# Convolution layers with two attention blocks over a batch of images

A Trainium2 kernel in Tile, and a series of changes to it. Each change is traced through the code, then its result is given.

`fast_kernel` keeps images, weights and intermediates in SBUF: constants in the `const` pool, eleven rotating `work` tiles of 4 KiB per partition, and four `ring` tiles for streamed weights. For each of the `B = 8` images it issues `cv1`, two rounds of `conv3`, `qkv`, `attention` and `cv2m`, and `cv2`, while pieces of the neighbouring image's work are issued in between by `pump`. TensorE accumulates in PSUM tiles of the `big`, `acc` and `mm` tags, ScalarE applies the activations, and VectorE does most of the elementwise work. The tensor, vector, scalar and sync engines are wrapped in `InOrder`, which records manual dependencies between instructions, and data dependencies between engines come from the tiles that instructions read and write. The attention omits the softmax maximum and accumulates its sums and reciprocals into `rng`, from which the end of `fast_kernel` derives `flag`.

## The inputs

The reference program's inputs, by name, type and shape:

~~~text
x: float32 [8, 512, 32, 32]
L0_conv_cv1_w: float32 [512, 512, 1, 1]
L0_conv_cv1_bn: float32 [4, 512]
L0_conv_cv2_w: float32 [512, 1024, 1, 1]
L0_conv_cv2_bn: float32 [4, 512]
L0_conv_m_cv1_w: float32 [2, 256, 256, 3, 3]
L0_conv_m_cv1_bn: float32 [2, 4, 256]
L0_conv_m_qkv_w: float32 [2, 768, 256, 1, 1]
L0_conv_m_rw: float32 [2, 1, 4, 64, 1, 32]
L0_conv_m_rh: float32 [2, 1, 4, 64, 32, 1]
L0_conv_m_cv2_w: float32 [2, 256, 256, 1, 1]
L0_conv_m_cv2_bn: float32 [2, 4, 256]
L1_conv_dw_w: float32 [512, 1, 3, 3]
L1_conv_dw_b: float32 [512]
L1_conv_bn1_g: float32 [512]
L1_conv_bn1_b: float32 [512]
L1_conv_bn1_m: float32 [512]
L1_conv_bn1_v: float32 [512]
L1_conv_pw_w: float32 [512, 512, 1, 1]
L1_conv_pw_b: float32 [512]
L1_conv_bn2_g: float32 [512]
L1_conv_bn2_b: float32 [512]
L1_conv_bn2_m: float32 [512]
L1_conv_bn2_v: float32 [512]
~~~

## The kernel

This version passes the check below. Parts that the changes do not touch are left out, as marked.

~~~python
from contextlib import ExitStack
import concourse.bass as bass
import concourse.tile as tile
from concourse import mybir
from concourse._compat import with_exitstack
from concourse.masks import make_identity
F32 = mybir.dt.float32
AF = mybir.ActivationFunctionType
ALU = mybir.AluOpType
AX = mybir.AxisListType
P = 128
B, C, F = 8, 512, 32
HW = F * F
KC = C // P
C2 = 256
HEADS, HD = 4, 64
GROUP = 16
NBN = 24
BN0, BN1, BN2, BN3, BN4, BN5 = 0, 4, 8, 12, 16, 20
V_BN, V_AB, V_DW, V_RW, V_RH = 0, 96, 104, 140, 268
V_N = 396
LIMIT = 1e20
PITCH = F // 4 + 1
NWORK = 11
NRING = 4
class InOrder:
    def __init__(self, tc, engine):
        self.tc, self.engine, self.last = tc, engine, None
    def __getattr__(self, name):
        method = getattr(self.engine, name)
        def call(*args, **kwargs):
            made = method(*args, **kwargs)
            if self.last is not None:
# ... lines 34 to 36 left out
                self.tc.add_manual_dep(made.ins, self.last, how, reason="in_order")
# ... lines 38 to 40 left out
class Engines:
    def __init__(self, tc):
        nc = tc.nc
        self.tensor, self.vector = InOrder(tc, nc.tensor), InOrder(tc, nc.vector)
        self.scalar, self.sync = InOrder(tc, nc.scalar), InOrder(tc, nc.sync)
        self.gpsimd = nc.gpsimd
@with_exitstack
def fast_kernel(
# ... lines 49 to 61 left out
):
    nc = Engines(tc)
    const = ctx.enter_context(tc.tile_pool(name="const", bufs=1))
    workp = ctx.enter_context(tc.tile_pool(name="work", bufs=NWORK))
    ringp = ctx.enter_context(tc.tile_pool(name="ring", bufs=NRING))
    dram = ctx.enter_context(tc.tile_pool(name="dram", bufs=1, space=bass.MemoryType.DRAM))
    small = ctx.enter_context(tc.tile_pool(name="small", bufs=4))
    ps_big = ctx.enter_context(tc.tile_pool(name="ps_big", bufs=2, space=bass.MemoryType.PSUM))
    ps_acc = ctx.enter_context(tc.tile_pool(name="ps_acc", bufs=3, space=bass.MemoryType.PSUM))
    ps_mm = ctx.enter_context(tc.tile_pool(name="ps_mm", bufs=1, space=bass.MemoryType.PSUM))
    def const_tile(shape, name):
        return const.tile(shape, F32, tag=name, name=name)
    def work_tile(name):
        return workp.tile([P, HW], F32, tag="work", name=name)
    def big_tile(name):
        return ps_big.tile([P, 2, 512], F32, tag="big", name=name)
    def bank_tile(name):
        return ps_acc.tile([P, 512], F32, tag="acc", name=name)
    pt = [const_tile([P, HW], f"pt{c}") for c in range(KC)]
    x_all = const_tile([P, KC, HW], "xt")
    xt = [x_all[:, c, :] for c in range(KC)]
    h_all = const_tile([P, KC, HW], "ht")
    ht = [h_all[:, c, :] for c in range(KC)]
    def load_chunk(dst, b, c):
        nc.sync.dma_start(dst[c], x[b, c * P : (c + 1) * P, :])
    def load(dst, b):
        for c in range(KC):
            load_chunk(dst, b, c)
# ... lines 90 to 104 left out
    u_dram = [
        [dram.tile([P, 2, 4, 2, P], F32, tag=f"u{l}_{i}", name=f"u{l}") for i in range(6)]
        for l in range(2)
    ]
    raw = [[t.rearrange("p a b -> p (a b)")[:, : 6 * C2] for t in (qy, kr, vt)]]
    spare = h_all.rearrange("p a b -> p (a b)")
    raw.append([spare[:, i * 6 * C2 : (i + 1) * 6 * C2] for i in range(2)])
    raw[1].append(x_all.rearrange("p a b -> p (a b)")[:, : 6 * C2])
    def load_raw(l, dy):
        nc.sync.dma_start(raw[l][dy], wm1[:, l, 3 * dy : 3 * dy + 3])
    for dy in range(3):
        load_raw(0, dy)
    ones = const_tile([P, 32], "ones")
    nc.gpsimd.memset(ones, 1.0)
    rng = const_tile([P, B * 2 * HEADS], "rng")
    rng_used = [0]
    mhalf = const_tile([P, NBN], "mhalf")
    nc.gpsimd.memset(mhalf, -0.5)
    for t in yp:
        nc.gpsimd.memset(t, 0.0)
    bn = v_sb[:, V_BN : V_BN + 4 * NBN].rearrange("p (f n) -> p f n", n=NBN)
    sc = const_tile([P, NBN], "sc")
    bi = const_tile([P, NBN], "bi")
    nc.vector.tensor_scalar(sc[:, :BN4], bn[:, 3, :BN4], 1e-3, None, ALU.add)
    nc.vector.tensor_scalar(sc[:, BN4:], bn[:, 3, BN4:], 1e-5, None, ALU.add)
    nc.gpsimd.tensor_tensor(sc, sc, mhalf, ALU.pow)
    nc.vector.tensor_tensor(sc, sc, bn[:, 0, :], ALU.mult)
    nc.vector.tensor_tensor(bi, bn[:, 2, :], sc, ALU.mult)
    nc.vector.tensor_tensor(bi, bn[:, 1, :], bi, ALU.subtract)
    ab = const_tile([P, 8], "ab")
    nc.vector.tensor_tensor(ab, v_sb[:, V_AB : V_AB + 8], sc[:, BN4:], ALU.mult)
    nc.vector.tensor_tensor(bi[:, BN4:], bi[:, BN4:], ab, ALU.add)
# ... lines 137 to 140 left out
    rh = v_sb[:, V_RH : V_RH + 4 * F].rearrange("p (l m h) -> p l m h", l=2, h=F)
    def act(o, i, func, n):
        nc.scalar.activation(o, i, func, bias=bi[:, n : n + 1], scale=sc[:, n : n + 1])
    def img(ap):
        return ap.rearrange("p (h w) -> p h w", w=F)
    def flat(ps):
        return ps.rearrange("p n f -> p (n f)")
    def by_phase(ap):
        return ap.rearrange("p (h t r) -> p r h t", t=F // 4, r=4)
    def phases(ap):
        return ap.rearrange("p (r h t) -> p r h t", h=F, t=F // 4)
    def rows(ap):
        return ap.rearrange("p (q t) -> p q t", t=F // 4)
# ... lines 154 to 157 left out
    def pump(bg, n=1):
        for _ in range(min(n, len(bg))):
            piece = bg.pop(0)
            if piece is None:
                return
            piece()
    def flush(bg):
        while bg:
            pump(bg, len(bg))
    PAIRS = ((1, 2), (3, 4), (0, 5))
    def transform_weights(l):
        tt, stt = nc.vector.tensor_tensor, nc.vector.scalar_tensor_tensor
        planes = {}
        def halves(t):
            return kc2(t[:, : 2 * C2]), kc2(t[:, 2 * C2 :])
        def along_rows(j, dy):
            g = [kc2(raw[l][dy][:, 2 * C2 * t : 2 * C2 * (t + 1)]) for t in range(3)]
            t = planes[j, dy] = work_tile("uplane")
            p, q = halves(t)
            if j == 2:
                nc.scalar.mul(p, g[0], 1.5)
                nc.scalar.mul(q, g[2], 6.0)
                return
            a, _ = halves(work_tile("wtmp"))
            if j == 0:
                tt(a, g[0], g[2], ALU.add)
# ... lines 184 to 189 left out
        def store(j, c, t):
            for m in range(2):
                src = t.rearrange("p (i m x) -> p i m x", i=2, m=2)[:, :, m]
                dst = u_dram[l][2 * j + m][:, :, c].rearrange("p i k o -> p i (k o)")
                nc.sync.dma_start(dst, src)
        def inner_rows(j):
            t = work_tile("ucomp")
# ... lines 197 to 202 left out
        def outer_rows(j):
            for c, dy in ((0, 0), (3, 2)):
                t = planes.pop((j, dy))
                nc.scalar.mul(t, t, 2.0)
                store(j, c, t)
        work = []
        for j in range(3):
            work += [lambda j=j, dy=dy: along_rows(j, dy) for dy in range(3)]
            work += [lambda j=j: inner_rows(j), lambda j=j: outer_rows(j)]
        return work
    def ring_sources():
# ... lines 214 to 223 left out
    def ring_load(n=1):
        for _ in range(n):
            if len(sources) <= held[0]:
                held[1] += bool(held[0])
                continue
            src = sources.pop(0)
            t = ringp.tile([P, 2048], F32, tag="ring", name="wring")
            o = t[:, : src[1]]
            if src[1] == 1024:
                o = o.rearrange("p (k o) -> p k o", o=P)
            nc.sync.dma_start(o, src[0])
            ring.append(t)
    class Weights:
        def __enter__(self):
            return ring.pop(0)
        def __exit__(self, *_):
            ring_load()
    def group_norm(src, dst, chunks):
        n = len(chunks)
        mv = small.tile([P, n, 2], F32, tag=f"mv{n}", name="mv", bufs=2)
        gm, rs, nb = (
            small.tile([P, n], F32, tag=f"{t}{n}", name=t, bufs=2) for t in ("gm", "rs", "nb")
        )
        def stats(i, c):
            st = small.tile([P, 2, 6], F32, tag="st", name="st")
            for h in range(2):
                nc.vector.bn_stats(st[:, h, :], src[c][:, h * 512 : (h + 1) * 512])
            nc.vector.bn_aggr(mv[:, i, :], st)
        d = small.tile([P, n], F32, tag=f"d{n}", name="d", bufs=2)
        def means():
            pm = ps_mm.tile([P, 512], F32, tag="mm", name="pm")
            nc.tensor.matmul(pm[:, :n], g_sb, mv[:, :, 0], start=True, stop=True)
            nc.vector.tensor_copy(gm, pm[:, :n])
            nc.vector.tensor_tensor(d, mv[:, :, 0], gm, ALU.subtract)
            nc.vector.tensor_tensor(d, d, d, ALU.mult)
            nc.vector.tensor_tensor(d, d, mv[:, :, 1], ALU.add)
        def deviations():
            pv = ps_mm.tile([P, 512], F32, tag="mm", name="pv")
            nc.tensor.matmul(pv[:, :n], g_sb, d, start=True, stop=True)
            nc.vector.tensor_scalar(rs, pv[:, :n], 1e-5, None, ALU.add)
            nc.gpsimd.tensor_tensor(rs, rs, mhalf[:, :n], ALU.pow)
            nc.vector.scalar_tensor_tensor(nb, gm, -1.0, rs, ALU.mult, ALU.mult)
        def apply(i, c):
            nc.scalar.activation(
                dst(c), src[c], AF.Identity, bias=nb[:, i : i + 1], scale=rs[:, i : i + 1]
            )
        work = [lambda i=i, c=c: stats(i, c) for i, c in enumerate(chunks)]
        work += [means, deviations]
        work += [lambda i=i, c=c: apply(i, c) for i, c in enumerate(chunks)]
        return work
    def layer1_front():
# ... lines 275 to 291 left out
        def prune(c):
            keep = small.tile([P, 1], F32, tag="keep", name="keep")
# ... lines 294 to 304 left out
    def layer1_back(b):
        box = {}
        def half(m, n):
            ps = bank_tile("ps_pw")
            for k in range(KC):
                nc.tensor.matmul(
                    ps,
                    wpw_sb[:, k, m * P : (m + 1) * P],
                    ht[k][:, n * 512 : (n + 1) * 512],
                    start=(k == 0),
                    stop=(k == KC - 1),
                )
            if n == 0:
                box[m] = work_tile("pw")
            act(box[m][:, n * 512 : (n + 1) * 512], ps, AF.Relu, BN5 + m)
        def finish(m):
            w = box.pop(m)
            keep = small.tile([P, 1], F32, tag="keep2", name="keep2")
            nc.vector.tensor_reduce(keep, w, AX.X, ALU.max)
            nc.vector.tensor_scalar(keep, keep, 1e-3, None, ALU.is_ge)
            nc.vector.scalar_tensor_tensor(xt[m], w, keep, xt[m], ALU.mult, ALU.add)
            nc.sync.dma_start(out[b, m * P : (m + 1) * P, :], xt[m])
        halves = [lambda m=m, n=n: half(m, n) for m in range(KC) for n in range(2)]
        return halves, [lambda m=m: finish(m) for m in range(KC)]
    def cv1():
        open_ = {}
        def first(m, ks):
            if m not in open_:
                open_[m] = big_tile("ps_cv1")
# ... lines 334 to 343 left out
            if ks[-1] == KC - 1:
                act(inner(yp[0], m - 2), by_phase(flat(ps)), AF.Silu, BN0 + m)
        def half(m, n):
            ps = bank_tile("ps_y0")
            for k in range(KC):
                nc.tensor.matmul(
                    ps,
                    w1_sb[:, k, m * P : (m + 1) * P],
                    pt[k][:, n * 512 : (n + 1) * 512],
                    start=(k == 0),
                    stop=(k == KC - 1),
                )
            dst = phases(y0[:, m, :])[:, :, n * 16 : n * 16 + 16]
            act(dst, by_phase(ps), AF.Silu, BN0 + m)
        return (
            [lambda m=m, ks=ks: first(m, ks) for m in (2, 3) for ks in ((0, 1), (2, 3))],
            [lambda m=m, n=n: half(m, n) for m in range(2) for n in range(2)],
        )
    def conv3(l, fill, early, ends_work):
# ... lines 363 to 377 left out
        def along_rows(j):
# ... lines 379 to 392 left out
            else:
                c, e = keep.pop("ce")
                g, h = temps()
                tt(g, d[0], d[2], ALU.subtract)
# ... lines 397 to 400 left out
        def across_rows(j, pair):
# ... lines 402 to 409 left out
            nc.scalar.copy(o[3][:, :, last], x[:, :, last, 0])
        def products(j):
            ps = big_tile("ps_c3")
            place = {1: 0, 0: 1, 2: 2, 3: 3}
            with Weights() as wt:
                u = wt.rearrange("p (i c k o) -> p i c k o", i=2, c=4, k=2)
                for c in (1, 2, 0, 3):
                    for i in range(2):
                        at = place[c] * 256 + i * P
                        for k in range(2):
                            nc.tensor.matmul(
                                flat(ps)[:, at : at + P],
                                u[:, i, c, k, :],
                                component(j, c)[:, (2 * i + k) * P : (2 * i + k + 1) * P],
                                start=(k == 0),
                                stop=(k == 1),
                            )
            return [rows(flat(ps)[:, place[c] * 256 : (place[c] + 1) * 256]) for c in range(4)]
        def rows_back(ms, dst):
            c1 = rows(work_tile("c1")[:, :256])
            nc.scalar.copy(c1, ms[1])
            o = dst.rearrange("p (q y t) -> p q y t", y=2, t=n8)
            even, odd = o[:, :, 0], o[:, :, 1]
            tt(even, ms[2], c1, ALU.add)
            tt(odd, c1, ms[2], ALU.subtract)
            tt(even, ms[0], even, ALU.add)
            tt(odd, odd, ms[3], ALU.subtract)
        inner_planes = [work_tile("mid") for _ in range(2)]
        outer_planes = [work_tile("mid") for _ in range(2)]
        ys = []
        def along_back(m):
            ab = inner_planes[m].rearrange("p (j i n) -> p j i n", j=2, i=2)
            sd, y = work_tile("sd"), work_tile("y")
            tt(sd[:, :512].rearrange("p (j n) -> p j n", j=2), ab[:, :, 0], ab[:, :, 1], ALU.add)
            tt(
                sd[:, 512:].rearrange("p (j n) -> p j n", j=2),
                ab[:, :, 0],
                ab[:, :, 1],
                ALU.subtract,
            )
            su, uu, dd, vv = (sd[:, i * 256 : (i + 1) * 256] for i in range(4))
            y4 = y.rearrange("p (r n) -> p r n", r=4)
            stt(y4[:, 0], uu, -0.25, su, ALU.mult, ALU.add)
            stt(y4[:, 3], vv, -2.0, dd, ALU.mult, ALU.add)
            stt(y4[:, 1], vv, -0.5, dd, ALU.mult, ALU.add)
            tt(y4[:, 2], su, uu, ALU.subtract)
            ys.append(y)
        def close(m, ms):
            pc = outer_planes[m][:, :512]
            rows_back(ms, pc)
            ends = ys[m].rearrange("p (r n) -> p r n", r=4)[:, 0:4:3]
            tt(ends, ends, pc.rearrange("p (r n) -> p r n", r=2), ALU.subtract)
            n = 2 * l + m
            nc.scalar.activation(
                z[:, m, :],
                ys[m],
                AF.Silu,
                bias=bi[:, BN2 + n : BN2 + n + 1],
                scale=sc12[:, n : n + 1],
            )
        across_rows(0, along_rows(0))
        pump(fill, early)
        across_rows(1, along_rows(1))
        pair = along_rows(2)
        rows_back(products(0), inner_planes[0][:, :512])
        across_rows(2, pair)
        rows_back(products(0), inner_planes[1][:, :512])
        rows_back(products(1), inner_planes[0][:, 512:])
        along_back(0)
        rows_back(products(1), inner_planes[1][:, 512:])
        pump(ends_work)
        along_back(1)
        ms = products(2)
        pump(ends_work)
        close(0, ms)
        ms = products(2)
        flush(fill)
        close(1, ms)
        flush(ends_work)
    def qkv(l, bg, counts):
        counts = list(counts)
        with Weights() as wt:
            w = wt[:, : 6 * C2].rearrange("p (k o) -> p k o", k=2)
            def products(ms):
                tiles = [big_tile("ps_qk") for _ in ms]
                for k in range(2):
                    for m, ps in zip(ms, tiles):
                        for n in range(2):
                            nc.tensor.matmul(
                                ps[:, n, :],
                                w[:, k, m * P : (m + 1) * P],
                                z[:, k, n * 512 : (n + 1) * 512],
                                start=(k == 0),
                                stop=(k == 1),
                            )
                return tiles
            pump(bg, counts.pop(0))
            for m, ps in enumerate(products((2, 3))):
                kk = phases(kr[:, m, :])
                full = [P, 4, F, F // 4]
                col = rw[:, l, m, :].rearrange("p (t r) -> p r t", r=4)
                row = rh[:, l, m, :].unsqueeze(1).unsqueeze(3)
                nc.vector.tensor_tensor(
                    kk, phases(flat(ps)), col.unsqueeze(2).to_broadcast(full), ALU.add
                )
                nc.gpsimd.tensor_tensor(kk, kk, row.to_broadcast(full), ALU.add)
                pump(bg, counts.pop(0))
            for g in range(2):
                ps = ps_big.tile([P, 4, C2], F32, tag="big", name="ps_v")
                for j in range(4):
                    jt = 4 * g + j
                    for k in range(2):
                        nc.tensor.matmul(
                            ps[:, j, :],
                            z[:, k, jt * P : (jt + 1) * P],
                            w[:, k, 2 * C2 : 3 * C2],
                            start=(k == 0),
                            stop=(k == 1),
                        )
                nc.scalar.copy(vt[:, 4 * g : 4 * g + 4, :], ps)
                pump(bg, counts.pop(0))
            for m in range(2):
                (ps,) = products((m,))
                nc.scalar.copy(qy[:, m, :], flat(ps))
                pump(bg, counts.pop(0))
    def attention(bg, when, tail):
        last = HW // P - 1
        steps = [(m, ih, jt) for m in range(2) for ih in range(2) for jt in range(HW // P)]
        es, sm, accs, rs = {}, {}, {}, {}
        quarters = [(r, c) for c in range(2) for r in range(2)]
        def half(r):
            return slice(r * HD, (r + 1) * HD)
        def scores(s):
            m, ih, jt = steps[s]
            ps = big_tile("ps_s")
            for a, c in quarters:
                j = jt * P + c * HD
                nc.tensor.matmul(
                    ps[half(c), a, :],
                    kr[half(a), m, j : j + HD],
                    qy[half(a), m, ih * 512 : (ih + 1) * 512],
                    start=True,
                    stop=True,
                )
            e = work_tile("e").rearrange("p (a n) -> p a n", a=2)
            nc.scalar.activation(flat(e), flat(ps), AF.Exp, scale=HD ** -0.5)
            es[s] = e
            if jt == 1:
                sm[m, ih] = work_tile("sum").rearrange("p (a n) -> p a n", a=2)
                nc.vector.tensor_tensor(flat(sm[m, ih]), flat(es[s - 1]), flat(e), ALU.add)
            elif jt:
                t = flat(sm[m, ih])
                nc.vector.tensor_tensor(t, t, flat(e), ALU.add)
        def values(s):
            m, ih, jt = steps[s]
            if jt == 0:
                accs[m, ih] = [bank_tile(f"ps_av{r}") for r in range(2)]
            e = es.pop(s)
            for r, a in quarters:
                h = 2 * m + a
                nc.tensor.matmul(
                    accs[m, ih][r][half(a), :],
                    vt[half(r), jt, h * HD : (h + 1) * HD],
                    e[half(r), a, :],
                    start=(jt == 0),
                    stop=(jt == last),
                )
            if jt == last:
                lo, hi = accs.pop((m, ih))
                part = work_tile("part")[:, :512]
                nc.scalar.copy(part, hi)
                zz = z[:, m, ih * 512 : (ih + 1) * 512]
                nc.vector.tensor_tensor(zz, lo, part, ALU.add)
        def sums(m):
            dn = ps_mm.tile([P, 512], F32, tag="mm", name="ps_dn")
            for i in range(4):
                t = sm[m, i // 2]
                nc.tensor.matmul(
                    dn[32 * i : 32 * (i + 1), :], ones, t[:, i % 2, :], start=True, stop=True
                )
            n = rng_used[0]
            rng_used[0] += 2
            r = work_tile("r")
            nc.scalar.activation(r[:, 512:], dn, AF.Copy, accum_out=rng[:, n : n + 1])
            def part(q):
                c = slice(q * 128, (q + 1) * 128)
                nc.vector.reciprocal(r[:, c], dn[:, c])
            def spread():
                wide = rs[m] = work_tile("rw")
                for i in range(4):
                    for h in range(2):
                        at = (i % 2) * HD + 32 * h
                        nc.scalar.dma_start(
                            wide[at : at + 32, (i // 2) * 512 : (i // 2 + 1) * 512],
                            r[32 * i : 32 * (i + 1), :512],
                        )
            def check():
                nc.scalar.activation(
                    r[:, 512:], r[:, :512], AF.Copy, accum_out=rng[:, n + 1 : n + 2]
                )
            return [lambda q=q: part(q) for q in range(4)], spread, check
        def scale(m):
            nc.vector.tensor_tensor(z[:, m, :], z[:, m, :], rs.pop(m), ALU.mult)
        for s in range(len(steps) + 2):
            if s < len(steps):
                scores(s)
            if s >= 2:
                values(s - 2)
            if s == 19:
                parts, spread, check = sums(0)
            if 20 <= s < 24:
                parts[s - 20]()
            if s == 25:
                spread()
                check()
            if s == 29:
                scale(0)
            if s in when:
                pump(bg)
        flush(bg)
        tail[0]()
        parts, spread, check = sums(1)
        for part in parts:
            part()
        spread()
        tail[1]()
        scale(1)
        check()
    def cv2m(l):
        for n in range(2):
            for m in range(2):
                ps = bank_tile("ps_m2")
                for k in range(2):
                    nc.tensor.matmul(
                        ps,
                        wm2_sb[:, l, k, m * P : (m + 1) * P],
                        z[:, k, n * 512 : (n + 1) * 512],
                        start=(k == 0),
                        stop=(k == 1),
                    )
                t = work_tile("m2")[:, :512]
                act(t, ps, AF.Silu, BN3 + 2 * l + m)
                r = slice(2 * n, 2 * n + 2)
                dst = inner(yp[1], m) if l == 0 else phases(qy[:, m, :])
                nc.vector.tensor_tensor(dst[:, r], phases(t), inner(yp[l], m)[:, r], ALU.add)
    def cv2():
        open_ = {}
        def rhs(k, n):
# ... lines 658 to 660 left out
            return (y0 if i == 0 else qy)[:, m, n * 512 : (n + 1) * 512]
        def products(m, ks):
            if m not in open_:
                open_[m] = big_tile("ps_cv2"), ring.pop(0)
            ps, wt = open_[m]
            w = wt[:, : 2 * KC * P].rearrange("p (k o) -> p k o", o=P)
            for k in ks:
                for n in range(2):
                    nc.tensor.matmul(
                        ps[:, n, :],
                        w[:, k, :],
                        rhs(k, n),
                        start=(k == 0),
                        stop=(k == 2 * KC - 1),
                    )
        def finish(m):
            ps, _ = open_.pop(m)
            ring_load()
            t = work_tile("c2")
            act(by_phase(t), phases(flat(ps)), AF.Silu, BN1 + m)
            nc.vector.tensor_tensor(xt[m], t, xt[m], ALU.add)
        return products, finish
    gn = group_norm(pt, lambda c: pt[c], range(KC))
    flush(gn)
    flush(transform_weights(0))
    ring_load(NRING)
    nc.sync.dma_start(wm2_sb, wm2)
    nc.sync.dma_start(wpw_sb, wpw)
    QUIET = (5, 8, 11, 14, 17, 18, 24, 26, 27, 28, 30, 31, 32, 33)
    halves, finishes, taps, before, late = [], [], [], [], []
    for b in range(B):
        first, y0_work = cv1()
        pump(first)
        pump(taps, 2)
        pump(late)
        pump(first)
        pump(taps, 2)
        pump(late)
        pump(before)
        pump(first)
        pump(taps, 2)
        pump(before)
        pump(first)
        pump(taps, 3)
        pump(y0_work, 2)
        conv3(0, y0_work, 1, [])
        if b == 0:
            for dy in range(3):
                load_raw(1, dy)
            taps = transform_weights(1)
        elif b + 1 < B:
            load(pt, b + 1)
        qkv(0, taps, (4, 2, 2, 2, 2, 2, 2))
        attention(taps, QUIET, (lambda: pump(halves), lambda: pump(halves, 2)))
        pump(finishes)
        if b == 0:
            held[0] = 0
            ring_load(held[1])
            load(pt, b + 1)
        cv2m(0)
        pump(halves, 2)
        conv3(1, halves, 1, finishes)
        load(xt, b)
        stats = group_norm(pt, lambda c: pt[c], range(KC)) if b + 1 < B else []
        qkv(1, [], (0,) * 7)
        products, finish = cv2()
        attention(
            stats[:KC],
            (6, 10, 14, 17),
            (lambda: products(0, (0, 1)), lambda: (products(0, (2, 3, 4, 5)), products(1, (0,)))),
        )
        stats = stats[KC:]
        cv2m(1)
        early, late, before, taps = layer1_front()
        products(1, (1, 2, 3))
        pump(stats)
        products(1, (4, 5))
        pump(stats)
        products(0, (6, 7))
        finish(0)
        pump(early)
        products(1, (6, 7))
        finish(1)
        pump(early)
        pump(stats, 2)
        products(2, (0, 1, 2))
        pump(early)
        pump(stats, 2)
        products(2, (3, 4))
        pump(early)
        products(2, (5, 6, 7))
        pump(before)
        finish(2)
        pump(taps, 3)
        pump(late)
        products(3, (0, 1, 2, 3))
        pump(taps, 3)
        pump(before)
        products(3, (4, 5, 6, 7))
        pump(taps, 4)
        finish(3)
        pump(late)
        halves, finishes = layer1_back(b)
    flush(late)
    flush(before)
    flush(taps)
    while halves:
        pump(halves, 2)
        pump(finishes)
    nc.vector.tensor_scalar(rng, rng, LIMIT, None, ALU.is_lt)
    oks = small.tile([P, 1], F32, tag="oks", name="oks", bufs=1)
    nc.vector.tensor_reduce(oks, rng, AX.X, ALU.min)
    pk = ps_mm.tile([P, 512], F32, tag="mm", name="pk")
    nc.tensor.matmul(pk[:1, :1], oks, ones[:, :1], start=True, stop=True)
    nc.vector.tensor_scalar(flag, pk[:1, :1], P - 0.5, None, ALU.is_lt)
@with_exitstack
def general_kernel(
    ctx: ExitStack,
# ... lines 779 to 789 left out
):
    nc = tc.nc
    const = ctx.enter_context(tc.tile_pool(name="g_const", bufs=1))
    epool = ctx.enter_context(tc.tile_pool(name="g_epool", bufs=2))
    accp = ctx.enter_context(tc.tile_pool(name="g_accp", bufs=1))
    small = ctx.enter_context(tc.tile_pool(name="g_small", bufs=4))
    ps_big = ctx.enter_context(tc.tile_pool(name="gps_big", bufs=2, space=bass.MemoryType.PSUM))
    ps_t = ctx.enter_context(tc.tile_pool(name="gps_t", bufs=2, space=bass.MemoryType.PSUM))
    ps_mm = ctx.enter_context(tc.tile_pool(name="gps_mm", bufs=2, space=bass.MemoryType.PSUM))
    def const_tile(shape, name):
        return const.tile(shape, F32, tag=name, name=name)
    pt = [const_tile([P, HW], f"pt{c}") for c in range(KC)]
    xt = [const_tile([P, HW], f"xt{c}") for c in range(KC)]
    def load(dst, b):
        for c in range(KC):
            nc.sync.dma_start(dst[c], x[bass.ds(b, 1), c * P : (c + 1) * P, :].rearrange("o c n -> (o c) n"))
    v_sb = const_tile([P, V_N], "v_sb")
    nc.scalar.dma_start(v_sb, vecs)
# ... lines 808 to 817 left out
    nc.scalar.dma_start(wqkv_sb, wqkv)
    nc.sync.dma_start(wm2_sb, wm2)
    nc.sync.dma_start(wm1_sb[:, 1], wm1[:, 1])
    nc.sync.dma_start(w2_sb, w2)
    nc.sync.dma_start(wpw_sb, wpw)
    ident = const_tile([P, P], "ident")
    make_identity(nc, ident)
    mhalf = const_tile([P, NBN], "mhalf")
    nc.gpsimd.memset(mhalf, -0.5)
    y0 = const_tile([P, 2, HW], "y0")
    yp = [const_tile([P, 2, F + 2, F + 2], f"yp{l}") for l in range(2)]
    for t in yp:
        nc.gpsimd.memset(t, 0.0)
    z = const_tile([P, 2, HW], "z")
    qy = const_tile([P, 2, HW], "qy")
    kr = const_tile([P, 2, HW], "kr")
    vt = const_tile([P, HW // P, C2], "vt")
    at = [const_tile([P, 4, 512], f"at{i}") for i in range(2)]
    bn = v_sb[:, V_BN : V_BN + 4 * NBN].rearrange("p (f n) -> p f n", n=NBN)
    sc = const_tile([P, NBN], "sc")
    bi = const_tile([P, NBN], "bi")
    nc.vector.tensor_scalar(sc[:, :BN4], bn[:, 3, :BN4], 1e-3, None, ALU.add)
    nc.vector.tensor_scalar(sc[:, BN4:], bn[:, 3, BN4:], 1e-5, None, ALU.add)
    nc.gpsimd.tensor_tensor(sc, sc, mhalf, ALU.pow)
    nc.vector.tensor_tensor(sc, sc, bn[:, 0, :], ALU.mult)
    nc.vector.tensor_tensor(bi, bn[:, 2, :], sc, ALU.mult)
# ... lines 844 to 849 left out
    rh = v_sb[:, V_RH : V_RH + 4 * F].rearrange("p (l m h) -> p l m h", l=2, h=F)
    def act(o, i, func, n):
        nc.scalar.activation(o, i, func, bias=bi[:, n : n + 1], scale=sc[:, n : n + 1])
    def img(ap):
        return ap.rearrange("p (h w) -> p h w", w=F)
    def flat(ps):
        return ps.rearrange("p n f -> p (n f)")
    def inner(t, m):
        return t[:, m, 1 : F + 1, 1 : F + 1]
    def group_norm(src, dst):
        mv = small.tile([P, KC, 2], F32, tag="mv", name="mv", bufs=2)
        gm = small.tile([P, KC], F32, tag="gm", name="gm", bufs=2)
        rs = small.tile([P, KC], F32, tag="rs", name="rs", bufs=2)
        def stats(c):
            st = small.tile([P, 2, 6], F32, tag="st", name="st")
            for n in range(2):
                nc.vector.bn_stats(st[:, n, :], src[c][:, n * 512 : (n + 1) * 512])
            nc.vector.bn_aggr(mv[:, c, :], st)
        def groups():
            pm = ps_mm.tile([P, 512], F32, tag="mm", name="pm")
            nc.tensor.matmul(pm[:, :KC], g_sb, mv[:, :, 0], start=True, stop=True)
            nc.vector.tensor_copy(gm, pm[:, :KC])
            d = small.tile([P, KC], F32, tag="d", name="d", bufs=2)
            nc.vector.tensor_tensor(d, mv[:, :, 0], gm, ALU.subtract)
            nc.vector.tensor_tensor(d, d, d, ALU.mult)
            nc.vector.tensor_tensor(d, d, mv[:, :, 1], ALU.add)
            pv = ps_mm.tile([P, 512], F32, tag="mm", name="pv")
            nc.tensor.matmul(pv[:, :KC], g_sb, d, start=True, stop=True)
            nc.vector.tensor_scalar(rs, pv[:, :KC], 1e-5, None, ALU.add)
            nc.gpsimd.tensor_tensor(rs, rs, mhalf[:, :KC], ALU.pow)
        def apply(c):
            nc.vector.tensor_scalar(
                dst[c], src[c], gm[:, c : c + 1], rs[:, c : c + 1], ALU.subtract, ALU.mult
            )
        work = [lambda c=c: stats(c) for c in range(KC)]
        work.append(groups)
        work += [lambda c=c: apply(c) for c in range(KC)]
        return work
    def layer1_front():
        work = group_norm(xt, pt)
        for c in range(KC):
            src = img(pt[c])
            acc = accp.tile([P, HW], F32, tag="acc", name="acc")
            dst = img(acc)
            def tap(t, c=c, src=src, dst=dst):
# ... lines 895 to 897 left out
                nc.vector.scalar_tensor_tensor(o, i, dw[:, c, t : t + 1], o, ALU.mult, ALU.add)
            def first(c=c, acc=acc):
                nc.vector.tensor_scalar(acc, pt[c], dw[:, c, 4:5], None, ALU.mult)
            def last(c=c, acc=acc):
                act(pt[c], acc, AF.Relu, BN4 + c)
                keep = small.tile([P, 1], F32, tag="keep", name="keep")
# ... lines 904 to 910 left out
    def layer1_back(b):
        for m in range(KC):
            ps = ps_big.tile([P, 2, 512], F32, tag="big", name="gps_pw")
            for k in range(KC):
                for n in range(2):
                    nc.tensor.matmul(
                        ps[:, n, :],
                        wpw_sb[:, k, m * P : (m + 1) * P],
                        pt[k][:, n * 512 : (n + 1) * 512],
                        start=(k == 0),
                        stop=(k == KC - 1),
                    )
            act(flat(ps), flat(ps), AF.Relu, BN5 + m)
            keep = small.tile([P, 1], F32, tag="keep2", name="keep2")
            nc.vector.tensor_reduce(keep, flat(ps), AX.X, ALU.max)
            nc.vector.tensor_scalar(keep, keep, 1e-3, None, ALU.is_ge)
            nc.vector.scalar_tensor_tensor(xt[m], flat(ps), keep, xt[m], ALU.mult, ALU.add)
            nc.sync.dma_start(out[bass.ds(b, 1), m * P : (m + 1) * P, :].rearrange("o c n -> (o c) n"), xt[m])
    def cv1():
        for m in (2, 3, 0, 1):
            ps = ps_big.tile([P, 2, 512], F32, tag="big", name="gps_cv1")
            for k in range(KC):
                for n in range(2):
                    nc.tensor.matmul(
                        ps[:, n, :],
                        w1_sb[:, k, m * P : (m + 1) * P],
                        pt[k][:, n * 512 : (n + 1) * 512],
                        start=(k == 0),
                        stop=(k == KC - 1),
                    )
            if m < 2:
                act(y0[:, m, :], flat(ps), AF.Silu, BN0 + m)
            else:
                act(inner(yp[0], m - 2), img(flat(ps)), AF.Silu, BN0 + m)
    def conv3(l):
        src = yp[l]
        for m in range(2):
            ps = ps_big.tile([P, 2, 512], F32, tag="big", name="gps_c3")
            for i in range(18):
                t, k = i // 2, i % 2
                dy, dx = t // 3, t % 3
                for n in range(2):
                    nc.tensor.matmul(
                        ps[:, n, :],
                        wm1_sb[:, l, t, m, k, :],
                        src[:, k, dy + 16 * n : dy + 16 * n + 16, dx : dx + F],
                        start=(i == 0),
                        stop=(i == 17),
                    )
            act(z[:, m, :], flat(ps), AF.Silu, BN2 + 2 * l + m)
    def qkv(l):
        for m in range(4):
            ps = ps_big.tile([P, 2, 512], F32, tag="big", name="gps_qk")
            for k in range(2):
                for n in range(2):
                    nc.tensor.matmul(
                        ps[:, n, :],
                        wqkv_sb[:, l, k, m * P : (m + 1) * P],
                        z[:, k, n * 512 : (n + 1) * 512],
                        start=(k == 0),
                        stop=(k == 1),
                    )
            if m < 2:
                nc.scalar.activation(qy[:, m, :], flat(ps), AF.Copy, scale=HD ** -0.5)
            else:
                kk = img(kr[:, m - 2, :])
                nc.vector.tensor_tensor(
                    kk,
                    img(flat(ps)),
                    rw[:, l, m - 2, :].unsqueeze(1).to_broadcast([P, F, F]),
                    ALU.add,
                )
                nc.gpsimd.tensor_tensor(
                    kk, kk, rh[:, l, m - 2, :].unsqueeze(2).to_broadcast([P, F, F]), ALU.add
                )
        for g in range(2):
            ps = ps_big.tile([P, 4, C2], F32, tag="big", name="gps_v")
            for j in range(4):
                jt = 4 * g + j
                for k in range(2):
                    nc.tensor.matmul(
                        ps[:, j, :],
                        z[:, k, jt * P : (jt + 1) * P],
                        wqkv_sb[:, l, k, 2 * C2 : 3 * C2],
                        start=(k == 0),
                        stop=(k == 1),
                    )
            nc.scalar.copy(vt[:, 4 * g : 4 * g + 4, :], ps)
    def attention(work):
# ... lines 1000 to 1003 left out
        def scores(s):
            h, ib, it = steps[s]
            r0, m, i0 = (h % 2) * HD, h // 2, ib * 512 + it * P
            ps = ps_big.tile([P, 2, 512], F32, tag="big", name="gps_s")
# ... lines 1008 to 1015 left out
            nmax = small.tile([P, 1], F32, tag="nmax", name="nmax")
            nc.vector.tensor_reduce(nmax, flat(ps), AX.X, ALU.max, negate=True)
            e = epool.tile([P, HW], F32, tag="e", name="e")
            den = small.tile([P, 1], F32, tag="den", name="den")
# ... lines 1020 to 1023 left out
        def transposes(s):
            it = steps[s][2]
            e = probs.pop(s)
            for half in range(2):
                pt_ = ps_t.tile([P, 4, P], F32, tag="t", name="gps_tr")
# ... lines 1029 to 1036 left out
        def values(s):
            h, ib, _ = steps[s]
            r0, m = (h % 2) * HD, h // 2
            pv = ps_mm.tile([P, 512], F32, tag="mm", name="gps_av")
# ... lines 1041 to 1060 left out
    def cv2m(l):
        for m in range(2):
            ps = ps_big.tile([P, 2, 512], F32, tag="big", name="gps_m2")
            for k in range(2):
                for n in range(2):
                    nc.tensor.matmul(
                        ps[:, n, :],
                        wm2_sb[:, l, k, m * P : (m + 1) * P],
                        z[:, k, n * 512 : (n + 1) * 512],
                        start=(k == 0),
                        stop=(k == 1),
                    )
            act(flat(ps), flat(ps), AF.Silu, BN3 + 2 * l + m)
            dst = inner(yp[1], m) if l == 0 else img(qy[:, m, :])
            nc.vector.tensor_tensor(dst, img(flat(ps)), inner(yp[l], m), ALU.add)
    def cv2():
        def rhs(k, n):
            i, m = k // 2, k % 2
            if i in (1, 2):
                return yp[i - 1][:, m, 1 + 16 * n : 17 + 16 * n, 1 : F + 1]
            return (y0 if i == 0 else qy)[:, m, n * 512 : (n + 1) * 512]
        for m in range(KC):
            ps = ps_big.tile([P, 2, 512], F32, tag="big", name="gps_cv2")
            for k in range(2 * KC):
                for n in range(2):
                    nc.tensor.matmul(
                        ps[:, n, :],
                        w2_sb[:, k, m * P : (m + 1) * P],
                        rhs(k, n),
                        start=(k == 0),
                        stop=(k == 2 * KC - 1),
                    )
            act(flat(ps), flat(ps), AF.Silu, BN1 + m)
            nc.vector.tensor_tensor(xt[m], flat(ps), xt[m], ALU.add)
# ... lines 1095 to 1109 left out
def conv_stack_kernel(tc, *args):
    nc = tc.nc
    with tc.tile_pool(name="flagp", bufs=1) as flagp:
        flag = flagp.tile([1, 1], mybir.dt.int32, tag="flag", name="flag")
# ... lines 1114 to 1117 left out
def kernel(**inputs):
# ... lines 1119 to 1164 left out
    for name, v in arrays.items():
        maps[f"in_{name}"] = v
        args.append(nc.dram_tensor(f"in_{name}", v.shape, F32, kind="ExternalInput").ap())
    args.append(nc.dram_tensor("out_0", (B, C, HW), F32, kind="ExternalOutput").ap())
# ... lines 1169 to 1173 left out
~~~

## The check

Each version is built for the chip and then run in the instruction-level simulator with its race detector on. The run must end, and the outputs must be finite and agree with the reference within bounds. A version can fail by a data race (a PSUM bank conflict among them), a semaphore race, a deadlock, NaN or inf, wrong values, a read of memory that it has not written, or a refusal by the build. The simulator fills memory that was never written with NaN and refuses most reads of bytes that still belong to an earlier tile. Tile gives a tile its slot at its first write; tiles of one tag take their slots in the order in which the code first writes them, while other ready work may be reordered; a deadlock over slots is found when the kernel is built.

## Change 1, to the kernel above

This one passes the check and is taken as given; a later change starts from it.

~~~diff
--- before.py
+++ after.py
@@ -118,6 +118,8 @@
     nc.gpsimd.memset(ones, 1.0)
     rng = const_tile([P, B * 2 * HEADS], "rng")
     rng_used = [0]
+    warm = const_tile([P, 2], "warm")
+    nc.gpsimd.memset(warm, 0.0)
     mhalf = const_tile([P, NBN], "mhalf")
     nc.gpsimd.memset(mhalf, -0.5)
     for t in yp:
@@ -479,12 +481,10 @@
         rows_back(products(1), inner_planes[1][:, 512:])
         pump(ends_work)
         along_back(1)
-        ms = products(2)
-        pump(ends_work)
-        close(0, ms)
-        ms = products(2)
+        close(0, products(2))
+        close(1, products(2))
+        nc.scalar.activation(warm[:, 1:], warm[:, :1], AF.Exp)
         flush(fill)
-        close(1, ms)
         flush(ends_work)
     def qkv(l, bg, counts):
         counts = list(counts)
@@ -597,19 +597,18 @@
             def spread():
                 wide = rs[m] = work_tile("rw")
                 for i in range(4):
-                    for h in range(2):
-                        at = (i % 2) * HD + 32 * h
-                        nc.scalar.dma_start(
-                            wide[at : at + 32, (i // 2) * 512 : (i // 2 + 1) * 512],
-                            r[32 * i : 32 * (i + 1), :512],
-                        )
+                    row = r[32 * i : 32 * i + 1, :512].unsqueeze(1).to_broadcast([1, HD, 512])
+                    nc.sync.dma_start(
+                        wide[half(i % 2), (i // 2) * 512 : (i // 2 + 1) * 512], row
+                    )
             def check():
                 nc.scalar.activation(
                     r[:, 512:], r[:, :512], AF.Copy, accum_out=rng[:, n + 1 : n + 2]
                 )
             return [lambda q=q: part(q) for q in range(4)], spread, check
-        def scale(m):
-            nc.vector.tensor_tensor(z[:, m, :], z[:, m, :], rs.pop(m), ALU.mult)
+        def scale(m, ih):
+            c = slice(ih * 512, (ih + 1) * 512)
+            nc.vector.tensor_tensor(z[:, m, c], z[:, m, c], rs[m][:, c], ALU.mult)
         for s in range(len(steps) + 2):
             if s < len(steps):
                 scores(s)
@@ -622,18 +621,18 @@
             if s == 25:
                 spread()
                 check()
-            if s == 29:
-                scale(0)
+            if s in (29, 30):
+                scale(0, s - 29)
             if s in when:
                 pump(bg)
         flush(bg)
-        tail[0]()
         parts, spread, check = sums(1)
         for part in parts:
             part()
         spread()
-        tail[1]()
-        scale(1)
+        tail()
+        scale(1, 0)
+        scale(1, 1)
         check()
     def cv2m(l):
         for n in range(2):
@@ -677,8 +676,10 @@
             ps, _ = open_.pop(m)
             ring_load()
             t = work_tile("c2")
-            act(by_phase(t), phases(flat(ps)), AF.Silu, BN1 + m)
-            nc.vector.tensor_tensor(xt[m], t, xt[m], ALU.add)
+            act(t, flat(ps), AF.Silu, BN1 + m)
+            o = xt[m].rearrange("p (h t r) -> p h t r", t=F // 4, r=4)
+            i = t.rearrange("p (r h t) -> p h t r", h=F, t=F // 4)
+            nc.vector.tensor_tensor(o, i, o, ALU.add)
         return products, finish
     gn = group_norm(pt, lambda c: pt[c], range(KC))
     flush(gn)
@@ -692,16 +693,16 @@
         first, y0_work = cv1()
         pump(first)
         pump(taps, 2)
-        pump(late)
         pump(first)
         pump(taps, 2)
+        pump(first)
+        pump(late)
+        pump(taps, 2)
+        pump(first)
         pump(late)
         pump(before)
-        pump(first)
         pump(taps, 2)
         pump(before)
-        pump(first)
-        pump(taps, 3)
         pump(y0_work, 2)
         conv3(0, y0_work, 1, [])
         if b == 0:
@@ -710,29 +711,25 @@
             taps = transform_weights(1)
         elif b + 1 < B:
             load(pt, b + 1)
-        qkv(0, taps, (4, 2, 2, 2, 2, 2, 2))
-        attention(taps, QUIET, (lambda: pump(halves), lambda: pump(halves, 2)))
+        qkv(0, taps, (4, 0, 3, 2, 2, 2, 0))
+        attention(taps, QUIET, lambda: pump(halves, 3))
         pump(finishes)
         if b == 0:
             held[0] = 0
             ring_load(held[1])
             load(pt, b + 1)
         cv2m(0)
-        pump(halves, 2)
+        pump(halves)
         conv3(1, halves, 1, finishes)
         load(xt, b)
         stats = group_norm(pt, lambda c: pt[c], range(KC)) if b + 1 < B else []
         qkv(1, [], (0,) * 7)
         products, finish = cv2()
-        attention(
-            stats[:KC],
-            (6, 10, 14, 17),
-            (lambda: products(0, (0, 1)), lambda: (products(0, (2, 3, 4, 5)), products(1, (0,)))),
-        )
+        attention(stats[:KC], (6, 10, 14, 17), lambda: products(0, range(6)))
         stats = stats[KC:]
         cv2m(1)
         early, late, before, taps = layer1_front()
-        products(1, (1, 2, 3))
+        products(1, (0, 1, 2, 3))
         pump(stats)
         products(1, (4, 5))
         pump(stats)
@@ -744,22 +741,23 @@
         pump(early)
         pump(stats, 2)
         products(2, (0, 1, 2))
-        pump(early)
         pump(stats, 2)
         products(2, (3, 4))
         pump(early)
         products(2, (5, 6, 7))
+        pump(early)
+        finish(2)
+        pump(late)
         pump(before)
-        finish(2)
         pump(taps, 3)
-        pump(late)
         products(3, (0, 1, 2, 3))
         pump(taps, 3)
         pump(before)
         products(3, (4, 5, 6, 7))
-        pump(taps, 4)
+        pump(taps)
         finish(3)
         pump(late)
+        pump(taps, 2)
         halves, finishes = layer1_back(b)
     flush(late)
     flush(before)
~~~

## Change 2, on top of change 1

~~~diff
--- before.py
+++ after.py
@@ -676,10 +676,8 @@
             ps, _ = open_.pop(m)
             ring_load()
             t = work_tile("c2")
-            act(t, flat(ps), AF.Silu, BN1 + m)
-            o = xt[m].rearrange("p (h t r) -> p h t r", t=F // 4, r=4)
-            i = t.rearrange("p (r h t) -> p h t r", h=F, t=F // 4)
-            nc.vector.tensor_tensor(o, i, o, ALU.add)
+            act(by_phase(t), phases(flat(ps)), AF.Silu, BN1 + m)
+            nc.vector.tensor_tensor(xt[m], t, xt[m], ALU.add)
         return products, finish
     gn = group_norm(pt, lambda c: pt[c], range(KC))
     flush(gn)
~~~

The change makes `finish` in `cv2` undo the phase order in the activation that writes `t`, so that the vector add into `xt[m]` uses flat views. Two things are to be checked: whether `by_phase(t)` and `phases(flat(ps))` pair the same pixel at every index, and whether `t` is wholly written in the pixel order of `xt[m]` before the add reads it.

`by_phase` maps "p (h t r) -> p r h t" with `t=F // 4` = 8 and `r=4`, so index (r, h, t) is position 32h + 4t + r of the tile. `phases` maps "p (r h t) -> p r h t", so the same index is column 256r + 8h + t of `flat(ps)`. Both views are [128, 4, 32, 8]. The version it starts from added position 256r + 8h + t of its flat copy to pixel 32h + 4t + r of `xt[m]`. The new activation makes that same pairing: column 300 has r = 1, h = 5, t = 4 and goes to pixel 177.

With r in 0..3 and t in 0..7, 4t + r takes each value 0..31 once, and 32h takes 32 rows, so one `act` writes all 1024 positions of `t`. Scale and bias are per partition, so column order does not matter to them. `nc.vector.tensor_tensor(xt[m], t, xt[m], ALU.add)` reads `t`, and Tile makes it wait for that write. The activation is still the first write of the one `c2` tile, so the order of slots is unchanged.

Verdict: it passes the check.

Result: the version passed the check.

## Change 3, to the kernel above

~~~diff
--- before.py
+++ after.py
@@ -677,8 +677,10 @@
             ps, _ = open_.pop(m)
             ring_load()
             t = work_tile("c2")
-            act(by_phase(t), phases(flat(ps)), AF.Silu, BN1 + m)
-            nc.vector.tensor_tensor(xt[m], t, xt[m], ALU.add)
+            act(t, flat(ps), AF.Silu, BN1 + m)
+            o = xt[m].rearrange("p (h t r) -> p h t r", t=F // 4, r=4)
+            i = t.rearrange("p (r h t) -> p h t r", h=F, t=F // 4)
+            nc.vector.tensor_tensor(o, i, o, ALU.add)
         return products, finish
     gn = group_norm(pt, lambda c: pt[c], range(KC))
     flush(gn)
~~~

The change makes `finish` in `cv2` write `t` in phase order and moves the reordering into the views of the vector add into `xt[m]`. Two things are to be checked: whether the views `o` and `i` name the same pixel at every index, and whether `bi` and `scale` are still applied per channel to the whole of `flat(ps)` before the add reads `t`.

`o` splits `xt[m]` as (h t r) with t = 8 and r = 4, so index (h, t, r) is pixel 32h + 4t + r. `i` splits the tile as (r h t) with h = 32 and t = 8, leaving 4 for r, so the same index is position 256r + 8h + t, at most 768 + 248 + 7 = 1023. Both views are [128, 32, 8, 4]. The removed activation sent column 256r + 8h + t of `flat(ps)` to 32h + 4t + r through `phases` and `by_phase`. The tile now keeps PSUM's column order, so the add joins the same pairs. `o` is both input and output, each element updating itself.

`act(t, flat(ps), AF.Silu, BN1 + m)` covers all 1024 columns of the two banks in one instruction. It takes `bi[:, n : n + 1]` and `sc[:, n : n + 1]`, one value per partition, and a partition is a channel, so reordering columns changes no operand. Silu acts on each element alone. The add on VectorE reads what ScalarE wrote, and Tile orders it behind that write. Both SBUF inputs start at partition 0.

Verdict: it passes the check.

Result: the version passed the check.

## Change 4, on top of change 3

~~~diff
--- before.py
+++ after.py
@@ -118,6 +118,8 @@
     nc.gpsimd.memset(ones, 1.0)
     rng = const_tile([P, B * 2 * HEADS], "rng")
     rng_used = [0]
+    warm = const_tile([P, 1], "warm")
+    nc.gpsimd.memset(warm, 0.0)
     mhalf = const_tile([P, NBN], "mhalf")
     nc.gpsimd.memset(mhalf, -0.5)
     for t in yp:
@@ -479,12 +481,10 @@
         rows_back(products(1), inner_planes[1][:, 512:])
         pump(ends_work)
         along_back(1)
-        ms = products(2)
-        pump(ends_work)
-        close(0, ms)
-        ms = products(2)
+        close(0, products(2))
+        close(1, products(2))
+        nc.scalar.activation(warm, warm, AF.Exp)
         flush(fill)
-        close(1, ms)
         flush(ends_work)
     def qkv(l, bg, counts):
         counts = list(counts)
@@ -597,12 +597,10 @@
             def spread():
                 wide = rs[m] = work_tile("rw")
                 for i in range(4):
-                    for h in range(2):
-                        at = (i % 2) * HD + 32 * h
-                        nc.scalar.dma_start(
-                            wide[at : at + 32, (i // 2) * 512 : (i // 2 + 1) * 512],
-                            r[32 * i : 32 * (i + 1), :512],
-                        )
+                    row = r[32 * i : 32 * i + 1, :512].unsqueeze(1).to_broadcast([1, HD, 512])
+                    nc.sync.dma_start(
+                        wide[half(i % 2), (i // 2) * 512 : (i // 2 + 1) * 512], row
+                    )
             def check():
                 nc.scalar.activation(
                     r[:, 512:], r[:, :512], AF.Copy, accum_out=rng[:, n + 1 : n + 2]
@@ -751,17 +749,19 @@
         products(2, (3, 4))
         pump(early)
         products(2, (5, 6, 7))
+        pump(early)
+        finish(2)
+        pump(late)
         pump(before)
-        finish(2)
         pump(taps, 3)
-        pump(late)
         products(3, (0, 1, 2, 3))
         pump(taps, 3)
         pump(before)
         products(3, (4, 5, 6, 7))
-        pump(taps, 4)
+        pump(taps)
         finish(3)
         pump(late)
+        pump(taps, 2)
         halves, finishes = layer1_back(b)
     flush(late)
     flush(before)
~~~

The change adds an in-place `Exp` on `warm` in each `conv3`, closes both outer planes before flushing the fill work, spreads reciprocals by sync-queue row broadcasts, and reorders the late pumps. Two things are to be checked: whether the value in `warm` stays finite through every repeated `conv3` call, and whether each broadcast row of `r` fills the `HD` partitions of `wide` that belong to its head and half.

`nc.gpsimd.memset(warm, 0.0)` clears the one column of `warm` once, before the image loop. Each `conv3` then issues `nc.scalar.activation(warm, warm, AF.Exp)`, so every call reads what the call before it wrote. The loop makes two calls for each of `B = 8` images, sixteen in all. From 0 the first four calls give 1, 2.718, 15.15 and about 3.8e6. The fifth, `conv3(0, y0_work, 1, [])` at b = 2, takes the exponential of 3.8e6, while fp32 overflows beyond exp(88.7). `warm` becomes inf on all partitions.

In `sums`, `ones` has 32 columns, so rows 32i to 32i + 31 of `dn` are equal and row `32 * i` of `r` stands for its block. Broadcast to `[1, HD, 512]`, it fills the 64 partitions of `half(i % 2)` in columns of half `i // 2`, the head and half that `sm[m, i // 2]` and `t[:, i % 2, :]` supplied. That place holds.

The diff uses `warm` only in its memset and this activation, so on a chip the inf would not reach `out`; the check still counts it as a failure.

Verdict: it produces NaN or inf.

Result: the version produced NaN or inf.

~~~text
NonfiniteError: dt.float32@warm_125_set:[[1, 128], [1, 1]]_acted has 128 nonfinite elements, 100%
~~~
